# Multiplying the distance kernel by the adjacency mask on the Pool engine, with its own double-buffered load

A Trainium2 kernel in raw Bass, reviewed for correctness before it was run.

## The reference

~~~python
import numpy as np
import jax
import jax.numpy as jnp
def _softmax(x, axis=-1):
    return jax.nn.softmax(x, axis=axis)
def _gelu(x):
    return jax.nn.gelu(x, approximate=True)
def _silu(x):
    return jax.nn.silu(x)
def _sigmoid(x):
    return jax.nn.sigmoid(x)
def _layernorm(x, axis=-1, eps=1e-05):
    m = jnp.mean(x, axis=axis, keepdims=True)
    v = jnp.var(x, axis=axis, keepdims=True)
    return (x - m) / jnp.sqrt(v + eps)
def _scatter_add(tgt, idx, src, axis=0):
    return tgt.at[idx].add(src)
def _segment_sum(src, seg, n):
    return jax.ops.segment_sum(src, seg, n)
kernel_name = 'mk_adj_preln_d2_adj_r2_253ead'
def setup_inputs(seed: int=0):
    np.random.seed(seed)
    _w = jnp.asarray
    def _rec_inputs():
        import jax
        import jax.numpy as jnp
        _gk = jax.random.key(seed)
        x = -0.0002928 + 1 * jax.random.normal(jax.random.fold_in(_gk, 1), (64, 128, 128), jnp.float32)
        _a = jax.random.bernoulli(jax.random.fold_in(_gk, 2), 0.125, (64, 128, 128))
        _a = jnp.logical_or(_a, jnp.swapaxes(_a, -1, -2))
        _a = jnp.logical_or(_a, jnp.eye(128, dtype=bool))
        _af = _a.astype(jnp.float32)
        _af = _af * jax.random.uniform(jax.random.fold_in(_gk, 3), (64, 128, 128), jnp.float32, 0.05, 1)
        adj = _af
        return (x, adj)
    x, adj = _rec_inputs()
    def _L0_gnn_setup():
        import jax, jax.numpy as jnp
        import numpy as np
        B, N, D, H = (8, 1024, 128, 512)
        RMS_EPS = 1e-06
        def _rmsnorm(h, w, eps=RMS_EPS):
            var = jnp.mean(jnp.square(h), axis=-1, keepdims=True)
            return h * jax.lax.rsqrt(var + eps) * w
        key = jax.random.key(seed)
        ks = jax.random.split(key, 5)
        x = jax.random.normal(ks[0], (B, N, D), dtype=jnp.float32)
        adjacency = jax.random.uniform(ks[1], (B, N, N), dtype=jnp.float32)
        epsilon = jnp.zeros((), dtype=jnp.float32)
        W1 = jax.random.normal(ks[2], (D, H), dtype=jnp.float32) * (1.0 / np.sqrt(D))
        b1 = jnp.zeros((H,), dtype=jnp.float32)
        rms_weight = jnp.ones((H,), dtype=jnp.float32)
        W2 = jax.random.normal(ks[3], (H, D), dtype=jnp.float32) * (1.0 / np.sqrt(H))
        b2 = jnp.zeros((D,), dtype=jnp.float32)
        return {'x': x, 'adjacency': adjacency, 'epsilon': epsilon, 'W1': W1, 'b1': b1, 'rms_weight': rms_weight, 'W2': W2, 'b2': b2}
    _L0_gnn_all = _L0_gnn_setup()
    _L0_gnn_in = {k: v for k, v in _L0_gnn_all.items() if k in ('epsilon', 'W1', 'b1', 'rms_weight', 'W2', 'b2')}
    del _L0_gnn_all
    def _L1_gnn_setup():
        import jax, jax.numpy as jnp
        import numpy as np
        from jax import lax
        DIM = 128
        EPS = 1e-05
        def _bn(h, g, b, m, v):
            scale = g / jnp.sqrt(v + EPS)
            return h * scale[None, :, None] + (b - m * scale)[None, :, None]
        def _conv1d(h, w, pad):
            return lax.conv_general_dilated(h, w, window_strides=(1,), padding=[(pad, pad)], dimension_numbers=('NCH', 'OIH', 'NCH'))
        key = jax.random.key(seed)
        ks = jax.random.split(key, 16)
        bs, n, d = (16, 1024, DIM)
        s = 0.05
        return {'x': jax.random.normal(ks[0], (bs, n, d), jnp.float32), 'mask': jnp.ones((bs, n, n), jnp.float32), 'w_se': jax.random.normal(ks[1], (3, d), jnp.float32) * s, 'b_se': jnp.zeros((3,), jnp.float32), 'conv1_w': jax.random.normal(ks[2], (d, d, 1), jnp.float32) * s, 'bn1_g': jnp.ones((d,), jnp.float32), 'bn1_b': jnp.zeros((d,), jnp.float32), 'bn1_m': jnp.zeros((d,), jnp.float32), 'bn1_v': jnp.ones((d,), jnp.float32), 'conv2_w': jax.random.normal(ks[3], (d, d, 17), jnp.float32) * s, 'bn2_g': jnp.ones((d,), jnp.float32), 'bn2_b': jnp.zeros((d,), jnp.float32), 'bn2_m': jnp.zeros((d,), jnp.float32), 'bn2_v': jnp.ones((d,), jnp.float32), 'w_msg': jax.random.normal(ks[4], (d, d), jnp.float32) * s, 'b_msg': jnp.zeros((d,), jnp.float32), 'w_ih': jax.random.normal(ks[5], (3 * d, 2 * d), jnp.float32) * s, 'b_ih': jnp.zeros((3 * d,), jnp.float32), 'w_hh': jax.random.normal(ks[6], (3 * d, d), jnp.float32) * s, 'b_hh': jnp.zeros((3 * d,), jnp.float32)}
    _L1_gnn_all = _L1_gnn_setup()
    _L1_gnn_in = {k: v for k, v in _L1_gnn_all.items() if k in ('w_se', 'b_se', 'conv1_w', 'bn1_g', 'bn1_b', 'bn1_m', 'bn1_v', 'conv2_w', 'bn2_g', 'bn2_b', 'bn2_m', 'bn2_v', 'w_msg', 'b_msg', 'w_ih', 'b_ih', 'w_hh', 'b_hh')}
    del _L1_gnn_all
    return {'x': x, 'adj': adj, 'L0_gnn_epsilon': _L0_gnn_in['epsilon'], 'L0_gnn_W1': _L0_gnn_in['W1'], 'L0_gnn_b1': _L0_gnn_in['b1'], 'L0_gnn_rms_weight': _L0_gnn_in['rms_weight'], 'L0_gnn_W2': _L0_gnn_in['W2'], 'L0_gnn_b2': _L0_gnn_in['b2'], 'L1_gnn_w_se': _L1_gnn_in['w_se'], 'L1_gnn_b_se': _L1_gnn_in['b_se'], 'L1_gnn_conv1_w': _L1_gnn_in['conv1_w'], 'L1_gnn_bn1_g': _L1_gnn_in['bn1_g'], 'L1_gnn_bn1_b': _L1_gnn_in['bn1_b'], 'L1_gnn_bn1_m': _L1_gnn_in['bn1_m'], 'L1_gnn_bn1_v': _L1_gnn_in['bn1_v'], 'L1_gnn_conv2_w': _L1_gnn_in['conv2_w'], 'L1_gnn_bn2_g': _L1_gnn_in['bn2_g'], 'L1_gnn_bn2_b': _L1_gnn_in['bn2_b'], 'L1_gnn_bn2_m': _L1_gnn_in['bn2_m'], 'L1_gnn_bn2_v': _L1_gnn_in['bn2_v'], 'L1_gnn_w_msg': _L1_gnn_in['w_msg'], 'L1_gnn_b_msg': _L1_gnn_in['b_msg'], 'L1_gnn_w_ih': _L1_gnn_in['w_ih'], 'L1_gnn_b_ih': _L1_gnn_in['b_ih'], 'L1_gnn_w_hh': _L1_gnn_in['w_hh'], 'L1_gnn_b_hh': _L1_gnn_in['b_hh']}
def reference(x, adj, L0_gnn_epsilon, L0_gnn_W1, L0_gnn_b1, L0_gnn_rms_weight, L0_gnn_W2, L0_gnn_b2, L1_gnn_w_se, L1_gnn_b_se, L1_gnn_conv1_w, L1_gnn_bn1_g, L1_gnn_bn1_b, L1_gnn_bn1_m, L1_gnn_bn1_v, L1_gnn_conv2_w, L1_gnn_bn2_g, L1_gnn_bn2_b, L1_gnn_bn2_m, L1_gnn_bn2_v, L1_gnn_w_msg, L1_gnn_b_msg, L1_gnn_w_ih, L1_gnn_b_ih, L1_gnn_w_hh, L1_gnn_b_hh):
    import jax
    import jax.numpy as jnp
    def _L0_gnn_ref(x, adjacency, epsilon, W1, b1, rms_weight, W2, b2):
        import jax, jax.numpy as jnp
        import numpy as np
        B, N, D, H = (8, 1024, 128, 512)
        RMS_EPS = 1e-06
        def _rmsnorm(h, w, eps=RMS_EPS):
            var = jnp.mean(jnp.square(h), axis=-1, keepdims=True)
            return h * jax.lax.rsqrt(var + eps) * w
        neighbor_sum = jnp.einsum('bnm,bmd->bnd', adjacency, x)
        agg = epsilon * x + neighbor_sum
        h = jnp.einsum('bnd,dh->bnh', agg, W1) + b1
        h = jax.nn.silu(_rmsnorm(h, rms_weight))
        out = jnp.einsum('bnh,hd->bnd', h, W2) + b2
        return out
    def _L1_gnn_ref(x, mask, w_se, b_se, conv1_w, bn1_g, bn1_b, bn1_m, bn1_v, conv2_w, bn2_g, bn2_b, bn2_m, bn2_v, w_msg, b_msg, w_ih, b_ih, w_hh, b_hh):
        import jax, jax.numpy as jnp
        import numpy as np
        from jax import lax
        DIM = 128
        EPS = 1e-05
        def _bn(h, g, b, m, v):
            scale = g / jnp.sqrt(v + EPS)
            return h * scale[None, :, None] + (b - m * scale)[None, :, None]
        def _conv1d(h, w, pad):
            return lax.conv_general_dilated(h, w, window_strides=(1,), padding=[(pad, pad)], dimension_numbers=('NCH', 'OIH', 'NCH'))
        d = x.shape[-1]
        xc = jnp.transpose(x, (0, 2, 1))
        h = _bn(_conv1d(xc, conv1_w, 0), bn1_g, bn1_b, bn1_m, bn1_v)
        h = jax.nn.relu(h)
        h = _bn(_conv1d(h, conv2_w, 8), bn2_g, bn2_b, bn2_m, bn2_v)
        x_conv = jnp.transpose(jax.nn.relu(h + xc), (0, 2, 1))
        s = x @ w_se.T + b_se
        sq = jnp.sum(s * s, axis=-1)
        dist = sq[:, :, None] + sq[:, None, :] - 2.0 * jnp.einsum('bnd,bmd->bnm', s, s)
        A = jnp.exp(-dist) * mask
        msg = jax.nn.relu(x @ w_msg.T + b_msg)
        x_nmp = jnp.einsum('bnm,bmd->bnd', A, msg)
        x_in = jnp.concatenate([x_conv, x_nmp], axis=-1)
        gi = x_in @ w_ih.T + b_ih
        gh = x @ w_hh.T + b_hh
        gi_r, gi_z, gi_n = (gi[..., :d], gi[..., d:2 * d], gi[..., 2 * d:])
        gh_r, gh_z, gh_n = (gh[..., :d], gh[..., d:2 * d], gh[..., 2 * d:])
        r = jax.nn.sigmoid(gi_r + gh_r)
        z = jax.nn.sigmoid(gi_z + gh_z)
        nn_ = jnp.tanh(gi_n + r * gh_n)
        return (1.0 - z) * nn_ + z * x
    h = jnp.maximum(_layernorm(x, axis=-1), 0.0)
    x = x + _L0_gnn_ref(h, adj, L0_gnn_epsilon, L0_gnn_W1, L0_gnn_b1, L0_gnn_rms_weight, L0_gnn_W2, L0_gnn_b2)
    h = jnp.maximum(_layernorm(x, axis=-1), 0.0)
    x = x + _L1_gnn_ref(h, adj, L1_gnn_w_se, L1_gnn_b_se, L1_gnn_conv1_w, L1_gnn_bn1_g, L1_gnn_bn1_b, L1_gnn_bn1_m, L1_gnn_bn1_v, L1_gnn_conv2_w, L1_gnn_bn2_g, L1_gnn_bn2_b, L1_gnn_bn2_m, L1_gnn_bn2_v, L1_gnn_w_msg, L1_gnn_b_msg, L1_gnn_w_ih, L1_gnn_b_ih, L1_gnn_w_hh, L1_gnn_b_hh)
    return x
_drawn_inputs = setup_inputs
def setup_inputs(seed=0):
    import zlib
    import numpy as np
    out = dict(_drawn_inputs(seed))
    spreads = {'L0_gnn_b1': (0.0, 0.797),
     'L0_gnn_rms_weight': (1.0, 0.2),
     'L0_gnn_b2': (0.0, 0.1),
     'L1_gnn_b_se': (0.0, 0.8),
     'L1_gnn_bn1_g': (1.0, 0.6),
     'L1_gnn_bn1_b': (0.0, 0.462),
     'L1_gnn_bn1_m': (0.0, 0.434),
     'L1_gnn_bn1_v': (1.0, 0.6),
     'L1_gnn_bn2_g': (1.0, 0.6),
     'L1_gnn_bn2_b': (0.0, 0.704),
     'L1_gnn_bn2_m': (0.0, 0.625),
     'L1_gnn_bn2_v': (1.0, 0.6),
     'L1_gnn_b_msg': (0.0, 0.1),
     'L1_gnn_b_ih': (0.0, 0.338),
     'L1_gnn_b_hh': (0.0, 0.483)}
    factors = {}
    for name, (base, spread) in spreads.items():
        noise = np.random.default_rng([zlib.crc32(name.encode()), seed]).standard_normal(out[name].shape)
        drawn = base * np.exp(spread * noise) if base else spread * noise
        out[name] = jnp.asarray(drawn.astype(out[name].dtype))
    for name, factor in factors.items():
        out[name] = (out[name] * factor).astype(out[name].dtype)
    return out
~~~

## The kernel before

This version gave wrong values:

~~~text
output 0 (64, 128, 128): relative error 3.976e-01 (under 2e-2 is asked for); farthest at (24, 106, 80): 7.578577518463135 for 3.7859811782836914
~~~

Parts that the change does not touch are left out, as marked.

~~~python
from contextlib import ExitStack
import numpy as np
import concourse.bass as bass
from concourse import mybir
from concourse.alu_op_type import AluOpType as ALU
F32 = mybir.dt.float32
F32R = mybir.dt.float32r
ACT = mybir.ActivationFunctionType
P = 128
GRAPHS = 64
PER = 4
T = PER * P
NG = GRAPHS // PER
HC = 4
TAPS = 17
HALF = TAPS // 2
PADDED = P + 2
LN_EPS, RMS_EPS, BN_EPS = 1e-5, 1e-6, 1e-5
SEEDS = 3
LOOP_FIRST, LOOP_END = 2, 12
W_COLS = {"w1": HC * P, "conv1": P, "msg": P, "hh": 3 * P, "w2": HC * P, "ih": 6 * P, "conv2": TAPS * P}
W_AT = {}
for _name in W_COLS:
    W_AT[_name] = sum(W_COLS[n] for n in W_AT)
W_TOTAL = sum(W_COLS.values())
V_NAMES = (["b1_0", "b1_1", "b1_2", "b1_3", "rms_0", "rms_1", "rms_2", "rms_3", "b2", "bse",
            "bn1_g", "bn2_g", "bn1_b", "bn2_b", "bn1_m", "bn2_m", "bn1_v", "bn2_v",
            "bih_r", "bih_z", "bih_n", "bhh_r", "bhh_z", "bhh_n"])
V_AT = {n: i for i, n in enumerate(V_NAMES)}
def build(nc, x_nodes, x_feats, adj_t, weights, w_se, vectors, b_msg, epsilon, out):
    with ExitStack() as ctx:
        def sb(name, shape, dt=F32):
            return ctx.enter_context(nc.sbuf_tensor(name, shape, dt))
        def sem(name):
            return ctx.enter_context(nc.semaphore(name))
        w_hi = sb("w_hi", [P, W_TOTAL], F32R)
        w_lo = sb("w_lo", [P, W_TOTAL], F32R)
        RAW = T * 4 + P
        w_raw = sb("w_raw", [P, RAW])
        w_se_sb = sb("w_se_sb", [P, P])
        vec = sb("vec", [P, len(V_NAMES)])
        b_msg_sb = sb("b_msg_sb", [P, PER, P])
        eps_col = sb("eps_col", [P, 1])
        eye = sb("eye", [P, P])
        eps_eye = sb("eps_eye", [P, PER, P])
        ones = sb("ones", [P, P])
        mean_col = sb("mean_col", [P, 1])
        minus_half = sb("minus_half", [P, PER])
        hb_bias = sb("hb_bias", [P, HC])
        bn_scale = sb("bn_scale", [P, 2])
        bn_root = sb("bn_root", [P, 2])
        bn_inv = sb("bn_inv", [P, 2])
        bn_ms = sb("bn_ms", [P, 2])
        bn_bias = sb("bn_bias", [P, 2])
        gate_sum = sb("gate_sum", [P, 2])
        gate_bias = sb("gate_bias", [P, 2])
        x_in = sb("x_in", [P, 2, PER, P])
        adj_in = sb("adj_in", [P, 2, PER, P])
        xT_in = sb("xT_in", [P, 2, T])
        stats1 = sb("stats1", [P, PER, 6])
        moments1 = sb("moments1", [P, PER, 2])
        var1 = sb("var1", [P, PER])
        rstd1 = sb("rstd1", [P, PER])
        shift1 = sb("shift1", [P, PER])
        norm1 = sb("norm1", [P, PER, P])
        h1 = sb("h1", [P, PER, P])
        adj_eps = sb("adj_eps", [P, PER, P])
        agg_hi = sb("agg_hi", [P, T], F32R)
        agg_lo = sb("agg_lo", [P, T], F32R)
        sq = sb("sq", [P, HC, T])
        hb = sb("hb", [P, 2, HC, T])
        ms_eps = sb("ms_eps", [P, PER])
        rms = sb("rms", [P, PER])
        diag = sb("diag", [P, PER, P])
        v = sb("v", [P, 2, T])
        tanh_v = sb("tanh_v", [P, 2, T])
        silu = sb("silu", [P, 2, T])
        silu_hi = sb("silu_hi", [P, HC, T], F32R)
        silu_lo = sb("silu_lo", [P, HC, T], F32R)
        x1 = sb("x1", [P, 2, T])
        stats2 = sb("stats2", [P, PER, 6])
        moments2 = sb("moments2", [P, PER, 2])
        var2 = sb("var2", [P, PER])
        rstd2 = sb("rstd2", [P, PER])
        shift2 = sb("shift2", [P, PER])
        norm2 = sb("norm2", [P, PER, P])
        h2_nodes = sb("h2_nodes", [P, PER, P])
        h2 = sb("h2", [P, 2, T])
        h2_hi = sb("h2_hi", [P, T], F32R)
        h2_lo = sb("h2_lo", [P, T], F32R)
        c1 = sb("c1", [P, PER, P])
        c1_hi = sb("c1_hi", [P, PER, PADDED], F32R)
        c1_lo = sb("c1_lo", [P, PER, PADDED], F32R)
        dist_l = sb("dist_l", [96, T])
        dist_r = sb("dist_r", [96, T])
        kernel_a = sb("kernel_a", [P, PER, P])
        msg = sb("msg", [P, PER, P])
        nmp_hi = sb("nmp_hi", [P, T], F32R)
        nmp_lo = sb("nmp_lo", [P, T], F32R)
        conv_sum = sb("conv_sum", [P, T])
        xc = sb("xc", [P, T])
        xc_hi = sb("xc_hi", [P, T], F32R)
        xc_lo = sb("xc_lo", [P, T], F32R)
        tanh_r = sb("tanh_r", [P, T])
        tanh_z = sb("tanh_z", [P, T])
        gh_n = sb("gh_n", [P, T])
        r_gh = sb("r_gh", [P, T])
        n_in = sb("n_in", [P, T])
        n_gate = sb("n_gate", [P, T])
        h_minus_n = sb("h_minus_n", [P, T])
        x1_plus_n = sb("x1_plus_n", [P, T])
        z_part = sb("z_part", [P, T])
        out_sb = sb("out_sb", [P, T])
        bank = [ctx.enter_context(nc.psum_tensor(f"bank{i}", [P, T], F32)) for i in range(8)]
        conv2_ps = bank[0]
        conv1_ps = agg_ps = dist_ps = x1_nodes_ps = bank[1]
        seed_ps = w2_ps = ms_ps = bank[2]
        msg_ps = nmp_ps = h2_ps = bank[3]
        rms_ps = r_ps = bank[4]
        z_ps, hn_ps, in_ps = bank[5], bank[6], bank[7]
        w1_ps = [bank[3], bank[5], bank[6], bank[7]]
        raw_loaded = [sem(f"raw_loaded{i}") for i in range(3)]
        small_loaded = sem("small_loaded")
        split_hi, split_lo = sem("split_hi"), sem("split_lo")
        const_ready, eye_zeroed, eye_ready = sem("const_ready"), sem("eye_zeroed"), sem("eye_ready")
        prep, root_ready = sem("prep"), sem("root_ready")
        x_loaded = [sem(f"x_loaded{i}") for i in range(2)]
        adj_loaded = [sem(f"adj_loaded{i}") for i in range(2)]
        xT_loaded = [sem(f"xT_loaded{i}") for i in range(2)]
        stats1_ready, moments1_ready, var1_ready = sem("stats1_ready"), sem("moments1_ready"), sem("var1_ready")
        rstd1_ready, shift1_ready, norm1_ready = sem("rstd1_ready"), sem("shift1_ready"), sem("norm1_ready")
        h1_ready, adj_eps_ready = sem("h1_ready"), sem("adj_eps_ready")
        agg_done, agg_hi_ready, agg_lo_ready = sem("agg_done"), sem("agg_hi_ready"), sem("agg_lo_ready")
        w1_done = [sem(f"w1_done{c}") for c in range(HC)]
        sq_ready = [sem(f"sq_ready{c}") for c in range(HC)]
        hb_ready = [sem(f"hb_ready{c}") for c in range(HC)]
        sq_pairs, sq_sum_ready = sem("sq_pairs"), sem("sq_sum_ready")
        ms_done, ms_eps_ready, rms_ready = sem("ms_done"), sem("ms_eps_ready"), sem("rms_ready")
        diag_ready, rms_done = sem("diag_ready"), sem("rms_done")
        v_ready = [sem(f"v_ready{c}") for c in range(HC)]
        tanh_ready = [sem(f"tanh_ready{c}") for c in range(HC)]
        silu_ready = [sem(f"silu_ready{c}") for c in range(HC)]
        silu_hi_ready = [sem(f"silu_hi_ready{c}") for c in range(HC)]
        silu_lo_ready = [sem(f"silu_lo_ready{c}") for c in range(HC)]
        w2_done, x1_ready, x1_nodes_done = sem("w2_done"), sem("x1_ready"), sem("x1_nodes_done")
        stats2_ready, moments2_ready, var2_ready = sem("stats2_ready"), sem("moments2_ready"), sem("var2_ready")
        rstd2_ready, shift2_ready, h2_nodes_ready = sem("rstd2_ready"), sem("shift2_ready"), sem("h2_nodes_ready")
        norm2_ready = sem("norm2_ready")
        h2_done, h2_ready, h2_hi_ready, h2_lo_ready = sem("h2_done"), sem("h2_ready"), sem("h2_hi_ready"), sem("h2_lo_ready")
        conv1_done, c1_ready, c1_hi_ready, c1_lo_ready = sem("conv1_done"), sem("c1_ready"), sem("c1_hi_ready"), sem("c1_lo_ready")
        seed_done, dist_ops_ready, dist_done, a_ready = sem("seed_done"), sem("dist_ops_ready"), sem("dist_done"), sem("a_ready")
        msg_done, msg_sum_ready, msg_ready = sem("msg_done"), sem("msg_sum_ready"), sem("msg_ready")
        nmp_done, nmp_hi_ready, nmp_lo_ready = sem("nmp_done"), sem("nmp_hi_ready"), sem("nmp_lo_ready")
        conv2_done, conv_sum_ready, xc_ready = sem("conv2_done"), sem("conv_sum_ready"), sem("xc_ready")
        xc_hi_ready, xc_lo_ready = sem("xc_hi_ready"), sem("xc_lo_ready")
        r_done, z_done, hn_done, in_done = sem("r_done"), sem("z_done"), sem("hn_done"), sem("in_done")
        tanh_r_ready, tanh_z_ready, gh_n_ready = sem("tanh_r_ready"), sem("tanh_z_ready"), sem("gh_n_ready")
        r_gh_ready, n_in_ready, n_ready = sem("r_gh_ready"), sem("n_in_ready"), sem("n_ready")
        h_minus_n_ready, x1_plus_n_ready = sem("h_minus_n_ready"), sem("x1_plus_n_ready")
        z_part_ready, out_ready, stored = sem("z_part_ready"), sem("out_ready"), sem("stored")
        def need(eng, semaphore, groups):
            if type(groups) is int:
                if groups <= 0:
                    return
                groups = min(groups, NG)
            eng.wait_ge(semaphore, groups)
        def need_load(eng, semaphores, g, parity):
            eng.wait_ge(semaphores[parity], g * 8 + (16 - 8 * parity))
        def steps(eng, step, first=-3, last=NG):
            for t in range(first, LOOP_FIRST):
                step(t, t % 2)
            with eng.Fori(LOOP_FIRST, LOOP_END, 2) as t:
                for k in range(2):
                    step(t + k if k else t, (LOOP_FIRST + k) % 2)
            for t in range(LOOP_END, last + 1):
                step(t, t % 2)
        def has(t, lag):
            return type(t) is not int or 0 <= t + lag < NG
        def w(part, name, block):
            at = W_AT[name] + block * P
            return part[:, at:at + P]
        def bias(name):
            return vec[:, V_AT[name]:V_AT[name] + 1]
        def cols(name, n):
            return vec[:, V_AT[name]:V_AT[name] + n]
        def graph(j):
            return slice(j * P, (j + 1) * P)
        raw_loads = [("w1", "conv1", "msg", "hh", "w2"), ("ih", "conv2a"), ("conv2b",)]
        RAW_CUTS = [0, W_AT["ih"], W_AT["ih"] + 2176, W_TOTAL]
        assert max(b - a for a, b in zip(RAW_CUTS, RAW_CUTS[1:])) <= RAW and len(raw_loads) == 3
        block = ctx.enter_context(nc.Block())
        @block.sync
        def _(sp):
            def load_x(g, parity):
                need(sp, norm1_ready, g - 1)
                sp.dma_start(x_in[:, parity], x_nodes[g]).then_inc(x_loaded[parity], 16)
                need(sp, adj_eps_ready, g - 1)
                sp.dma_start(adj_in[:, parity], adj_t[g]).then_inc(adj_loaded[parity], 16)
            def load_xT(g, parity):
                need(sp, x1_ready, g - 1)
                sp.dma_start(xT_in[:, parity], x_feats[g]).then_inc(xT_loaded[parity], 16)
            def store(g):
                need(sp, out_ready, g + 1)
                sp.dma_start(out[g], out_sb[:]).then_inc(stored, 16)
            def load_raw(i):
                if i:
                    sp.wait_ge(split_hi, i)
                    sp.wait_ge(split_lo, i)
                a, b = RAW_CUTS[i:i + 2]
                sp.dma_start(w_raw[:, 0:b - a], weights[:, a:b]).then_inc(raw_loaded[i], 16)
            sp.dma_start(vec[:], vectors).then_inc(small_loaded, 16)
            sp.dma_start(eps_col[:], epsilon.partition_broadcast(P)).then_inc(small_loaded, 16)
            sp.dma_start(b_msg_sb[:], b_msg.partition_broadcast(P)).then_inc(small_loaded, 16)
            sp.dma_start(w_se_sb[:], w_se).then_inc(small_loaded, 16)
            load_x(0, 0)
            load_raw(0)
            load_x(1, 1)
            load_xT(0, 0)
            load_raw(1)
            load_xT(1, 1)
            load_raw(2)
            def step(t, parity):
                if has(t, 4) and not (type(t) is int and t + 4 < 2):
                    load_x(t + 4, parity)
                if has(t, 2) and not (type(t) is int and t + 2 < 2):
                    load_xT(t + 2, parity)
                if has(t, -1):
                    store(t - 1)
            for t in range(-2, 1):
                step(t, t % 2)
            with sp.Fori(1, 11, 2) as t:
                for k in range(2):
                    step(t + k if k else t, (1 + k) % 2)
            for t in range(11, NG + 1):
                step(t, t % 2)
            sp.wait_ge(stored, 16 * NG)
        @block.tensor
        def _(pe):
            def exact(out_ps, name, block_, hi, lo, first, last):
                nc.tensor.matmul(out_ps, w(w_hi, name, block_), hi, start=first, stop=False)
                nc.tensor.matmul(out_ps, w(w_hi, name, block_), lo, start=False, stop=False)
                return nc.tensor.matmul(out_ps, w(w_lo, name, block_), hi, start=False, stop=last)
            def conv1(g):
                need(pe, h2_hi_ready, g + 1)
                need(pe, h2_lo_ready, g + 1)
                exact(conv1_ps[:], "conv1", 0, h2_hi[:], h2_lo[:], True, True).then_inc(conv1_done, 1)
            def seeds(g):
                need(pe, ms_eps_ready, g + 2)
                need(pe, h2_ready, g + 1)
                h = h2[:, g_parity(g)]
                nc.tensor.matmul(seed_ps[:], w_se_sb[:], h, start=True, stop=True).then_inc(seed_done, 1)
            def messages(g):
                for j in range(PER):
                    ps = msg_ps[:, graph(j)]
                    nc.tensor.matmul(ps, h2_hi[:, graph(j)], w(w_hi, "msg", 0), start=True, stop=False)
                    nc.tensor.matmul(ps, h2_hi[:, graph(j)], w(w_lo, "msg", 0), start=False, stop=False)
                    last = nc.tensor.matmul(ps, h2_lo[:, graph(j)], w(w_hi, "msg", 0), start=False, stop=True)
# ... lines 258 to 277 left out
            def distances(g):
# ... lines 279 to 281 left out
                for j in range(PER):
                    last = nc.tensor.matmul(dist_ps[:, graph(j)], dist_l[:, graph(j)], dist_r[:, graph(j)],
                                            start=True, stop=True)
                last.then_inc(dist_done, 1)
# ... lines 286 to 288 left out
                if part == 0:
                    need(pe, c1_hi_ready, g + 1)
                    need(pe, c1_lo_ready, g + 1)
                    need(pe, conv_sum_ready, g)
                ps = conv2_ps[:].rearrange("p (g n) -> p g n", n=P)
                for k in taps[cuts[part]:cuts[part + 1]]:
                    s = k - HALF
                    a, b = max(0, -s) & ~1, P - (max(0, s) & ~1)
                    o, hi, lo = (ps[:, :, a:b], c1_hi[:, :, a + s + 1:b + s + 1], c1_lo[:, :, a + s + 1:b + s + 1])
                    last = exact(o, "conv2", k, hi, lo, k == taps[0], k == taps[-1])
                if part == 3:
                    last.then_inc(conv2_done, 1)
            def w2(g, c):
                if c == 0:
                    need(pe, dist_ops_ready, g)
                need(pe, silu_hi_ready[c], g + 1)
                need(pe, silu_lo_ready[c], g + 1)
                last = exact(w2_ps[:], "w2", c, silu_hi[:, c], silu_lo[:, c], c == 0, c == HC - 1)
                if c == HC - 1:
                    last.then_inc(w2_done, 1)
            def gather(g):
                need(pe, a_ready, g + 1)
                need(pe, msg_ready, g + 1)
                need(pe, sq_ready[0], g + 3)
                need(pe, hb_ready[0], g + 3)
                for j in range(PER):
                    last = nc.tensor.matmul(nmp_ps[:, graph(j)], msg[:, j], kernel_a[:, j], start=True, stop=True)
                last.then_inc(nmp_done, 1)
            def x1_by_nodes(g, parity):
                need(pe, x1_ready, g + 1)
                need(pe, a_ready, g)
                for j in range(PER):
                    last = nc.tensor.transpose(x1_nodes_ps[:, graph(j)], x1[:, parity, graph(j)], eye[:])
                last.then_inc(x1_nodes_done, 1)
            def mean_squares(g):
                need(pe, sq_sum_ready, g + 1)
                need(pe, x1_ready, g)
                for j in range(PER):
                    last = nc.tensor.matmul(ms_ps[:, j:j + 1], sq[:, 0, graph(j)], mean_col[:], start=True, stop=True)
                last.then_inc(ms_done, 1)
            def h2_by_features(g):
                need(pe, h2_nodes_ready, g + 1)
                need(pe, nmp_hi_ready, g)
                need(pe, nmp_lo_ready, g)
                for j in range(PER):
                    last = nc.tensor.transpose(h2_ps[:, graph(j)], h2_nodes[:, j], eye[:])
                last.then_inc(h2_done, 1)
            def gates_early(g):
                need(pe, nmp_hi_ready, g + 1)
                need(pe, nmp_lo_ready, g + 1)
                need(pe, v_ready[HC - 1], g + 2)
                exact(r_ps[:], "hh", 0, h2_hi[:], h2_lo[:], True, False)
                exact(r_ps[:], "ih", 3, nmp_hi[:], nmp_lo[:], False, False)
                for c in range(1, HC):
                    need(pe, sq_ready[c], g + 3)
                    need(pe, hb_ready[c], g + 3)
                exact(z_ps[:], "hh", 1, h2_hi[:], h2_lo[:], True, False)
                exact(z_ps[:], "ih", 4, nmp_hi[:], nmp_lo[:], False, False)
                exact(hn_ps[:], "hh", 2, h2_hi[:], h2_lo[:], True, True).then_inc(hn_done, 1)
                exact(in_ps[:], "ih", 5, nmp_hi[:], nmp_lo[:], True, False)
            def gates_late(g):
# ... lines 350 to 405 left out
        def _(act):
# ... lines 407 to 414 left out
            def r_and_z(g):
                need(act, r_done, g + 1)
                need(act, r_gh_ready, g)
                nc.scalar.activation(tanh_r[:], r_ps[:], ACT.Tanh, bias=gate_bias[:, 0:1], scale=0.5).then_inc(tanh_r_ready, 1)
                need(act, hn_done, g + 1)
                nc.scalar.activation(gh_n[:], hn_ps[:], ACT.Identity, bias=bias("bhh_n")).then_inc(gh_n_ready, 1)
                need(act, z_done, g + 1)
                need(act, z_part_ready, g)
                nc.scalar.activation(tanh_z[:], z_ps[:], ACT.Tanh, bias=gate_bias[:, 1:2], scale=0.5).then_inc(tanh_z_ready, 1)
            def n_of(g):
                need(act, n_in_ready, g + 1)
# ... lines 426 to 428 left out
            def conv1_relu(g):
                need(act, conv1_done, g + 1)
                need(act, c1_hi_ready, g)
                need(act, c1_lo_ready, g)
                nc.scalar.activation(c1[:].rearrange("p g n -> p (g n)"), conv1_ps[:], ACT.Relu, bias=bn_bias[:, 0:1],
                                     scale=bn_scale[:, 0:1]).then_inc(c1_ready, 1)
            def distance_operands(g):
                need(act, seed_done, g + 1)
                need(act, dist_done, g)
                nc.scalar.activation(dist_l[0:32], seed_ps[0:32], ACT.Identity, bias=bias("bse")[0:32])
                nc.scalar.activation(dist_r[0:32], seed_ps[0:32], ACT.Identity, bias=bias("bse")[0:32])
                nc.scalar.activation(dist_l[32:64], seed_ps[32:64], ACT.Square, bias=bias("bse")[32:64])
                nc.scalar.activation(dist_r[64:96], seed_ps[64:96], ACT.Square, bias=bias("bse")[64:96]).then_inc(dist_ops_ready, 1)
            def aggregate_high(g):
                need(act, agg_done, g + 1)
                need(act, w1_done[HC - 1], g)
                nc.scalar.copy(agg_hi[:], agg_ps[:]).then_inc(agg_hi_ready, 1)
            def silu_tanh(g):
                for c in range(HC):
                    need(act, v_ready[c], g + 1)
                    need(act, silu_ready[(c + 2) % HC], g + (1 if c >= 2 else 0))
                    nc.scalar.activation(tanh_v[:, c % 2], v[:, c % 2], ACT.Tanh).then_inc(tanh_ready[c], 1)
            def hidden(g, parity):
                for c in range(HC):
                    need(act, w1_done[c], g + 1)
                    if c == 0:
                        need(act, ms_done, g)
                        need(act, v_ready[HC - 1], g - 1)
                    nc.scalar.activation(sq[:, c], w1_ps[c][:], ACT.Square, bias=bias(f"b1_{c}")).then_inc(sq_ready[c], 1)
                    nc.scalar.activation(hb[:, parity, c], w1_ps[c][:], ACT.Identity, bias=hb_bias[:, c:c + 1],
                                         scale=bias(f"rms_{c}")).then_inc(hb_ready[c], 1)
            def exponential(g):
                need(act, dist_done, g + 1)
                need(act, nmp_done, g)
                nc.scalar.activation(kernel_a[:].rearrange("p g n -> p (g n)"), dist_ps[:], ACT.Exp, scale=2.0).then_inc(a_ready, 1)
            def gathered_high(g):
                need(act, nmp_done, g + 1)
                need(act, in_done, g)
                nc.scalar.copy(nmp_hi[:], nmp_ps[:]).then_inc(nmp_hi_ready, 1)
            def h2_full(g, parity):
                need(act, h2_done, g + 1)
                need(act, h_minus_n_ready, g - 1)
                nc.scalar.copy(h2[:, parity], h2_ps[:]).then_inc(h2_ready, 1)
            def step(t, parity):
                if has(t, -1):
                    r_and_z(t - 1)
                if has(t, 0):
                    conv1_relu(t)
                if has(t, -1):
                    n_of(t - 1)
                if has(t, 0):
                    distance_operands(t)
                if has(t, 2):
                    aggregate_high(t + 2)
                if type(t) is int and t == -2:
                    split_high(1)
                if has(t, 1):
                    silu_tanh(t + 1)
                if type(t) is int and t == -1:
                    split_high(2)
                if has(t, 2):
                    hidden(t + 2, parity)
                if has(t, 0):
                    exponential(t)
                    gathered_high(t)
# ... lines 494 to 497 left out
        def _(dve):
# ... lines 499 to 512 left out
            chained(nc.vector.tensor_scalar(bn_root[:], cols("bn1_v", 2), BN_EPS, None, ALU.add))
            chained(nc.vector.tensor_scalar(cols("rms_0", HC), cols("rms_0", HC), 0.5, None, ALU.mult))
            chained(nc.vector.tensor_tensor(hb_bias[:], cols("b1_0", HC), cols("rms_0", HC), ALU.mult))
            chained(nc.vector.tensor_tensor(gate_sum[:], cols("bih_r", 2), cols("bhh_r", 2), ALU.add))
            chained(nc.vector.tensor_scalar(gate_bias[:], gate_sum[:], 0.5, None, ALU.mult))
            dve.wait_ge(root_ready, 1)
            chained(nc.vector.reciprocal(bn_inv[:], bn_root[:]))
            chained(nc.vector.tensor_tensor(bn_scale[:], bn_inv[:], cols("bn1_g", 2), ALU.mult))
            chained(nc.vector.tensor_tensor(bn_ms[:], bn_scale[:], cols("bn1_m", 2), ALU.mult))
            chained(nc.vector.tensor_tensor(bn_bias[:], cols("bn1_b", 2), bn_ms[:], ALU.subtract))
            def split_low(i):
# ... lines 524 to 527 left out
            def reset_and_input(g):
                need(dve, tanh_r_ready, g + 1)
                need(dve, gh_n_ready, g + 1)
                need(dve, n_in_ready, g)
                nc.vector.scalar_tensor_tensor(r_gh[:], tanh_r[:], 1.0, gh_n[:], ALU.add, ALU.mult).then_inc(r_gh_ready, 1)
                need(dve, r_gh_ready, g + 1)
                need(dve, in_done, g + 1)
                need(dve, n_ready, g)
                nc.vector.scalar_tensor_tensor(n_in[:], r_gh[:], 0.5, in_ps[:], ALU.mult, ALU.add).then_inc(n_in_ready, 1)
            def conv1_split(g):
                need(dve, c1_ready, g + 1)
# ... lines 539 to 543 left out
            def message_relu(g):
                need(dve, msg_done, g + 1)
                need(dve, nmp_done, g)
                nc.vector.tensor_tensor(msg[:], msg_ps[:].rearrange("p (g n) -> p g n", n=P), b_msg_sb[:],
                                        ALU.add).then_inc(msg_sum_ready, 1)
# ... lines 549 to 553 left out
            def v_of(g, parity, c):
# ... lines 555 to 557 left out
                need(dve, silu_ready[(c + 2) % HC], g + (1 if c >= 2 else 0))
                nc.vector.tensor_tensor(v[:, c % 2], rms_ps[:], hb[:, parity, c], ALU.mult).then_inc(v_ready[c], 1)
            def silu_of(g, c):
                need(dve, tanh_ready[c], g + 1)
                need(dve, silu_lo_ready[(c + 2) % HC], g + (1 if c >= 2 else 0))
                nc.vector.scalar_tensor_tensor(silu[:, c % 2], tanh_v[:, c % 2], 1.0, v[:, c % 2], ALU.add,
                                               ALU.mult).then_inc(silu_ready[c], 1)
                need(dve, silu_ready[c], g + 1)
                need(dve, w2_done, g)
                nc.vector.tensor_copy(silu_hi[:, c], silu[:, c % 2]).then_inc(silu_hi_ready[c], 1)
            def state(g):
                need(dve, h_minus_n_ready, g + 1)
                need(dve, tanh_z_ready, g + 1)
                need(dve, out_ready, g)
                nc.vector.scalar_tensor_tensor(z_part[:], tanh_z[:], 1.0, h_minus_n[:], ALU.add, ALU.mult).then_inc(z_part_ready, 1)
                need(dve, z_part_ready, g + 1)
                need(dve, x1_plus_n_ready, g + 1)
                dve.wait_ge(stored, g * 16) if type(g) is not int or g > 0 else None
                nc.vector.scalar_tensor_tensor(out_sb[:], z_part[:], 0.5, x1_plus_n[:], ALU.mult, ALU.add).then_inc(out_ready, 1)
            def layernorm1_stats(g, parity):
                need_load(dve, x_loaded, g, parity)
                for j in range(PER):
                    last = nc.vector.bn_stats(stats1[:, j], x_in[:, parity, j])
# ... lines 581 to 590 left out
            def layernorm1_apply(g, parity):
                need(dve, rstd1_ready, g + 1)
                nc.vector.scalar_tensor_tensor(shift1[:], moments1[:, :, 0], -1.0, rstd1[:], ALU.mult, ALU.mult).then_inc(shift1_ready, 1)
                need(dve, shift1_ready, g + 1)
                need(dve, h1_ready, g)
                for j in range(PER):
                    last = nc.vector.tensor_scalar(norm1[:, j], x_in[:, parity, j], rstd1[:, j:j + 1], shift1[:, j:j + 1],
                                                   ALU.mult, ALU.add)
                last.then_inc(norm1_ready, 1)
                need(dve, norm1_ready, g + 1)
# ... lines 601 to 605 left out
            def residual1(g, parity):
                need(dve, w2_done, g + 1)
                need_load(dve, xT_loaded, g, parity)
                need(dve, x1_plus_n_ready, g - 1)
                nc.vector.scalar_tensor_tensor(x1[:, parity], w2_ps[:], bias("b2"), xT_in[:, parity], ALU.add,
# ... lines 611 to 629 left out
            def layernorm2_apply(g):
                need(dve, rstd2_ready, g + 1)
                nc.vector.scalar_tensor_tensor(shift2[:], moments2[:, :, 0], -1.0, rstd2[:], ALU.mult, ALU.mult).then_inc(shift2_ready, 1)
                need(dve, shift2_ready, g + 1)
                need(dve, h2_done, g)
                for j in range(PER):
                    last = nc.vector.tensor_scalar(norm2[:, j], x1_nodes_ps[:, graph(j)], rstd2[:, j:j + 1],
                                                   shift2[:, j:j + 1], ALU.mult, ALU.add)
                last.then_inc(norm2_ready, 1)
                need(dve, norm2_ready, g + 1)
                nc.vector.tensor_scalar(h2_nodes[:], norm2[:], 0.0, None, ALU.max).then_inc(h2_nodes_ready, 1)
            def rms_diagonal(g):
                need(dve, rms_ready, g + 1)
                need(dve, rms_done, g)
                for j in range(PER):
                    last = nc.vector.tensor_scalar(diag[:, j], eye[:], rms[:, j:j + 1], None, ALU.mult)
                last.then_inc(diag_ready, 1)
            def conv2_relu(g, parity):
                need(dve, conv2_done, g + 1)
                need(dve, h2_ready, g + 1)
                need(dve, xc_ready, g)
                nc.vector.scalar_tensor_tensor(conv_sum[:], conv2_ps[:], bn_scale[:, 1:2], h2[:, parity], ALU.mult,
                                               ALU.add).then_inc(conv_sum_ready, 1)
                need(dve, conv_sum_ready, g + 1)
# ... lines 654 to 714 left out
            steps(dve, step)
        @block.gpsimd
        def _(pool):
            nc.gpsimd.memset(eye[:], 0.0).then_inc(eye_zeroed, 1)
            pool.wait_ge(eye_zeroed, 1)
            nc.gpsimd.affine_select(out=eye[:], in_=eye[:], compare_op=ALU.not_equal, fill=1.0, base=0,
                                    pattern=[[-1, P]], channel_multiplier=1).then_inc(eye_ready, 1)
            pool.wait_ge(eye_ready, 1)
            pool.wait_ge(small_loaded, 64)
            for j in range(PER):
                last = nc.gpsimd.tensor_scalar(eps_eye[:, j], eye[:], eps_col[:, 0:1], None, ALU.mult)
            last.then_inc(eye_zeroed, 1)
            pool.wait_ge(eye_zeroed, 2)
            pool.wait_ge(const_ready, 1)
            def blend_inputs(g, parity):
                need(pool, n_ready, g + 1)
                need(pool, z_part_ready, g)
                nc.gpsimd.tensor_tensor(h_minus_n[:], h2[:, parity], n_gate[:], ALU.subtract).then_inc(h_minus_n_ready, 1)
                need(pool, out_ready, g)
                nc.gpsimd.tensor_tensor(x1_plus_n[:], x1[:, parity], n_gate[:], ALU.add).then_inc(x1_plus_n_ready, 1)
            def silu_low(g):
                for c in range(HC):
                    need(pool, silu_hi_ready[c], g + 1)
                    nc.gpsimd.tensor_tensor(silu_lo[:, c], silu[:, c % 2], silu_hi[:, c].bitcast(F32),
                                            ALU.subtract).then_inc(silu_lo_ready[c], 1)
            def square_sum(g):
                need(pool, sq_ready[1], g + 1)
                nc.gpsimd.tensor_tensor(sq[:, 0], sq[:, 0], sq[:, 1], ALU.add)
                need(pool, sq_ready[3], g + 1)
                nc.gpsimd.tensor_tensor(sq[:, 2], sq[:, 2], sq[:, 3], ALU.add).then_inc(sq_pairs, 1)
                need(pool, sq_pairs, g + 1)
                nc.gpsimd.tensor_tensor(sq[:, 0], sq[:, 0], sq[:, 2], ALU.add).then_inc(sq_sum_ready, 1)
            def rstd1_of(g):
                need(pool, var1_ready, g + 1)
                need(pool, norm1_ready, g)
                nc.gpsimd.tensor_tensor(rstd1[:], var1[:], minus_half[:], ALU.pow).then_inc(rstd1_ready, 1)
            def adjacency_eps(g, parity):
                need_load(pool, adj_loaded, g, parity)
                need(pool, agg_done, g)
                nc.gpsimd.tensor_tensor(adj_eps[:], adj_in[:, parity], eps_eye[:], ALU.add).then_inc(adj_eps_ready, 1)
            def rms_of(g):
                need(pool, ms_eps_ready, g + 1)
                need(pool, diag_ready, g)
                nc.gpsimd.tensor_tensor(rms[:], ms_eps[:], minus_half[:], ALU.pow).then_inc(rms_ready, 1)
            def rstd2_of(g):
                need(pool, var2_ready, g + 1)
                need(pool, h2_nodes_ready, g)
                nc.gpsimd.tensor_tensor(rstd2[:], var2[:], minus_half[:], ALU.pow).then_inc(rstd2_ready, 1)
            def step(t, parity):
                if has(t, -1):
                    blend_inputs(t - 1, 1 - parity)
                if has(t, 1):
                    silu_low(t + 1)
                if has(t, 3):
                    rstd1_of(t + 3)
                if has(t, 2):
                    square_sum(t + 2)
                if has(t, 3):
                    adjacency_eps(t + 3, 1 - parity)
                if has(t, 2):
                    rms_of(t + 2)
                if has(t, 1):
                    rstd2_of(t + 1)
            steps(pool, step)
def kernel(x, adj, **p):
    import concourse.bacc as bacc
    from concourse.bass_utils import run_bass_kernel_spmd
    def grouped(a, order):
        a = np.asarray(a).reshape(NG, PER, P, P).transpose(0, *(1 + k for k in order))
        return np.ascontiguousarray(a.reshape(NG, P, T))
    arr = {k: np.asarray(a) for k, a in p.items()}
    g1 = lambda name: arr["L1_gnn_" + name]
    parts = {
        "w1": arr["L0_gnn_W1"],
        "conv1": g1("conv1_w")[:, :, 0].T,
        "msg": g1("w_msg").T,
        "hh": g1("w_hh").T,
        "w2": arr["L0_gnn_W2"].reshape(HC, P, P).transpose(1, 0, 2).reshape(P, HC * P),
        "ih": g1("w_ih").reshape(3 * P, 2, P).transpose(2, 1, 0).reshape(P, 6 * P),
        "conv2": g1("conv2_w").transpose(1, 2, 0).reshape(P, TAPS * P),
    }
    weights = np.concatenate([parts[n] for n in W_COLS], axis=1)
    w_se = np.zeros((P, P), np.float32)
    bse = np.zeros(P, np.float32)
    for q in range(3):
        w_se[:, 32 * q:32 * q + SEEDS] = g1("w_se").T
        bse[32 * q:32 * q + SEEDS] = g1("b_se")
    vectors = {"bse": bse, "b2": arr["L0_gnn_b2"]}
# ... lines 803 to 811 left out
    inputs = {
        "x_nodes": grouped(x, (1, 0, 2)),
        "x_feats": grouped(x, (2, 0, 1)),
        "adj_t": grouped(adj, (2, 0, 1)),
        "weights": np.ascontiguousarray(weights),
        "w_se": w_se,
        "vectors": np.ascontiguousarray(np.stack([vectors[n] for n in V_NAMES], axis=1)),
        "b_msg": np.ascontiguousarray(np.tile(g1("b_msg"), PER)),
# ... lines 820 to 822 left out
    args = [nc.dram_tensor(n, a.shape, mybir.dt.from_np(a.dtype), kind="ExternalInput").ap() for n, a in inputs.items()]
    out = nc.dram_tensor("out", (NG, P, T), F32, kind="ExternalOutput").ap()
# ... lines 825 to 829 left out
~~~

## The change

The second layer's message matrix is `exp(-dist) * mask`, with the adjacency as the mask, and this version adds that product. Sync loads `adj_t[g]` a second time into a two-slot `mask_in`. The Scalar engine writes the exponential to a new `exp_dist`, and the Pool engine multiplies the two into `kernel_a` for the gather matmul. A new semaphore `exp_ready` marks the PSUM read, and `a_ready` now marks the masked product.

~~~diff
--- before.py
+++ after.py
@@ -56,8 +56,9 @@
         gate_bias = sb("gate_bias", [P, 2])
         x_in = sb("x_in", [P, 2, PER, P])
         adj_in = sb("adj_in", [P, 2, PER, P])
         xT_in = sb("xT_in", [P, 2, T])
+        mask_in = sb("mask_in", [P, 2, PER, P])
         stats1 = sb("stats1", [P, PER, 6])
         moments1 = sb("moments1", [P, PER, 2])
         var1 = sb("var1", [P, PER])
         rstd1 = sb("rstd1", [P, PER])
@@ -92,8 +93,9 @@
         c1_hi = sb("c1_hi", [P, PER, PADDED], F32R)
         c1_lo = sb("c1_lo", [P, PER, PADDED], F32R)
         dist_l = sb("dist_l", [96, T])
         dist_r = sb("dist_r", [96, T])
+        exp_dist = sb("exp_dist", [P, PER, P])
         kernel_a = sb("kernel_a", [P, PER, P])
         msg = sb("msg", [P, PER, P])
         nmp_hi = sb("nmp_hi", [P, T], F32R)
         nmp_lo = sb("nmp_lo", [P, T], F32R)
@@ -126,8 +128,9 @@
         prep, root_ready = sem("prep"), sem("root_ready")
         x_loaded = [sem(f"x_loaded{i}") for i in range(2)]
         adj_loaded = [sem(f"adj_loaded{i}") for i in range(2)]
         xT_loaded = [sem(f"xT_loaded{i}") for i in range(2)]
+        mask_loaded = [sem(f"mask_loaded{i}") for i in range(2)]
         stats1_ready, moments1_ready, var1_ready = sem("stats1_ready"), sem("moments1_ready"), sem("var1_ready")
         rstd1_ready, shift1_ready, norm1_ready = sem("rstd1_ready"), sem("shift1_ready"), sem("norm1_ready")
         h1_ready, adj_eps_ready = sem("h1_ready"), sem("adj_eps_ready")
         agg_done, agg_hi_ready, agg_lo_ready = sem("agg_done"), sem("agg_hi_ready"), sem("agg_lo_ready")
@@ -148,8 +151,9 @@
         norm2_ready = sem("norm2_ready")
         h2_done, h2_ready, h2_hi_ready, h2_lo_ready = sem("h2_done"), sem("h2_ready"), sem("h2_hi_ready"), sem("h2_lo_ready")
         conv1_done, c1_ready, c1_hi_ready, c1_lo_ready = sem("conv1_done"), sem("c1_ready"), sem("c1_hi_ready"), sem("c1_lo_ready")
         seed_done, dist_ops_ready, dist_done, a_ready = sem("seed_done"), sem("dist_ops_ready"), sem("dist_done"), sem("a_ready")
+        exp_ready = sem("exp_ready")
         msg_done, msg_sum_ready, msg_ready = sem("msg_done"), sem("msg_sum_ready"), sem("msg_ready")
         nmp_done, nmp_hi_ready, nmp_lo_ready = sem("nmp_done"), sem("nmp_hi_ready"), sem("nmp_lo_ready")
         conv2_done, conv_sum_ready, xc_ready = sem("conv2_done"), sem("conv_sum_ready"), sem("xc_ready")
         xc_hi_ready, xc_lo_ready = sem("xc_hi_ready"), sem("xc_lo_ready")
@@ -198,8 +202,11 @@
                 sp.dma_start(adj_in[:, parity], adj_t[g]).then_inc(adj_loaded[parity], 16)
             def load_xT(g, parity):
                 need(sp, x1_ready, g - 1)
                 sp.dma_start(xT_in[:, parity], x_feats[g]).then_inc(xT_loaded[parity], 16)
+            def load_mask(g, parity):
+                need(sp, a_ready, g - 1)
+                sp.dma_start(mask_in[:, parity], adj_t[g]).then_inc(mask_loaded[parity], 16)
             def store(g):
                 need(sp, out_ready, g + 1)
                 sp.dma_start(out[g], out_sb[:]).then_inc(stored, 16)
             def load_raw(i):
@@ -223,8 +230,10 @@
                 if has(t, 4) and not (type(t) is int and t + 4 < 2):
                     load_x(t + 4, parity)
                 if has(t, 2) and not (type(t) is int and t + 2 < 2):
                     load_xT(t + 2, parity)
+                if has(t, 1):
+                    load_mask(t + 1, 1 - parity)
                 if has(t, -1):
                     store(t - 1)
             for t in range(-2, 1):
                 step(t, t % 2)
@@ -315,9 +324,9 @@
                     last = nc.tensor.matmul(nmp_ps[:, graph(j)], msg[:, j], kernel_a[:, j], start=True, stop=True)
                 last.then_inc(nmp_done, 1)
             def x1_by_nodes(g, parity):
                 need(pe, x1_ready, g + 1)
-                need(pe, a_ready, g)
+                need(pe, exp_ready, g)
                 for j in range(PER):
                     last = nc.tensor.transpose(x1_nodes_ps[:, graph(j)], x1[:, parity, graph(j)], eye[:])
                 last.then_inc(x1_nodes_done, 1)
             def mean_squares(g):
@@ -458,10 +467,10 @@
                     nc.scalar.activation(hb[:, parity, c], w1_ps[c][:], ACT.Identity, bias=hb_bias[:, c:c + 1],
                                          scale=bias(f"rms_{c}")).then_inc(hb_ready[c], 1)
             def exponential(g):
                 need(act, dist_done, g + 1)
-                need(act, nmp_done, g)
-                nc.scalar.activation(kernel_a[:].rearrange("p g n -> p (g n)"), dist_ps[:], ACT.Exp, scale=2.0).then_inc(a_ready, 1)
+                need(act, a_ready, g)
+                nc.scalar.activation(exp_dist[:].rearrange("p g n -> p (g n)"), dist_ps[:], ACT.Exp, scale=2.0).then_inc(exp_ready, 1)
             def gathered_high(g):
                 need(act, nmp_done, g + 1)
                 need(act, in_done, g)
                 nc.scalar.copy(nmp_hi[:], nmp_ps[:]).then_inc(nmp_hi_ready, 1)
@@ -751,8 +760,13 @@
             def adjacency_eps(g, parity):
                 need_load(pool, adj_loaded, g, parity)
                 need(pool, agg_done, g)
                 nc.gpsimd.tensor_tensor(adj_eps[:], adj_in[:, parity], eps_eye[:], ALU.add).then_inc(adj_eps_ready, 1)
+            def masked(g, parity):
+                need(pool, exp_ready, g + 1)
+                need_load(pool, mask_loaded, g, parity)
+                need(pool, nmp_done, g)
+                nc.gpsimd.tensor_tensor(kernel_a[:], exp_dist[:], mask_in[:, parity], ALU.mult).then_inc(a_ready, 1)
             def rms_of(g):
                 need(pool, ms_eps_ready, g + 1)
                 need(pool, diag_ready, g)
                 nc.gpsimd.tensor_tensor(rms[:], ms_eps[:], minus_half[:], ALU.pow).then_inc(rms_ready, 1)
@@ -768,8 +782,10 @@
                 if has(t, 3):
                     rstd1_of(t + 3)
                 if has(t, 2):
                     square_sum(t + 2)
+                if has(t, 0):
+                    masked(t, parity)
                 if has(t, 3):
                     adjacency_eps(t + 3, 1 - parity)
                 if has(t, 2):
                     rms_of(t + 2)
~~~

## The check

The check is the build for the chip, then a run in the instruction-level simulator with its race detector on. The run must end, and the outputs must be finite and agree with the reference within bounds. The ways it can end:

A. it passes
B. a data race: two accesses to the same memory (SBUF, PSUM or DRAM) that nothing orders, a PSUM bank conflict among them
C. a semaphore race: a wait that different increments can meet, or an increment or clear that is not ordered with a wait and can change what the wait sees
D. deadlock or hang: instructions wait on each other for ever, whether the build finds the cycle, the simulator stops, or the run times out
E. NaN or inf turns up in an output or on the way
F. wrong values: finite, but they differ from the reference by more than the check allows
G. a read of memory that was never written or still holds another tile's data, or an access out of bounds
H. the build refuses the kernel: no space, an operand or instruction that the hardware rules do not allow, or a check of the builder such as low-precision accumulation
I. the chip stops the program with an error

## The review, before the run

**Mask orientation.** `gather` contracts `msg[:, j]` with `kernel_a[:, j]` over partitions. So `kernel_a[m, j, n]` must hold `A[n, m]`. `grouped(adj, (2, 0, 1))` yields `[g, m, j, n] = adj[n, m]`, which matches. The exponential is symmetric, so only the mask's orientation matters. The rest of the visible algebra agrees with the reference: tanh-form SiLU and sigmoids, batch-norm folding, conv taps, `ih` blocks and the final blend. The missing mask explains the earlier error.

**`mask_in`.** Sync writes it and Pool reads it.
- At step t the load is `load_mask(t + 1, 1 - parity)`. Graph group 0 goes to slot 0 at t=-1, 1 to slot 1 at t=0, and 2 to slot 0 at t=1. The last is 15, at t=14.
- Pool reads slot t%2. `need_load` asks for 16 at g=0 and g=1, then 32 at g=2 and g=3, matching one 16-increment per load per slot.
- Reuse: `need(sp, a_ready, g - 1)` means group g-2, the last reader of that slot, is finished. The increment for g+2 is therefore issued only after the wait for g was met, so no two loads share a wait.

**`exp_dist`.** ACT writes it and Pool reads it after `need(pool, exp_ready, g + 1)`. ACT overwrites it only after `need(act, a_ready, g)`, that is, after the previous product.

**`kernel_a`.** Pool writes it after `need(pool, nmp_done, g)`, so the previous gather has finished reading. PE reads it after `need(pe, a_ready, g + 1)`.

**Bank 1.** `x1_by_nodes` overwrites the distances, and its wait is now `need(pe, exp_ready, g)`. ACT's read of the bank ends there, so this equals the old protection. The `nmp_done` wait dropped from `exponential(t)` loses nothing, because `gathered_high(t-1)`, earlier in ACT's queue, already waited for the same count. `gather` keeps its own waits on `sq_ready[0]` and `hb_ready[0]` for bank 3.

**Deadlock.** This deserves the least trust, since the PE and DVE step orders are not shown. `masked(t)` now holds up `adjacency_eps(t+3)`, `rms_of(t+2)` and `rstd2_of(t+1)` until `exponential(t)` has run.
- `rstd2_of(t+1)` already needed `x1_by_nodes(t+1)`, hence that exponential.
- `rms_of(t+2)` feeds `rms_ps`, which shares bank 4 with `r_ps` of group t. Its broadcast cannot precede the distances of t.
- `adjacency_eps(t+3)` feeds an aggregation that bank 1 sharing and ACT's order place in step t+1.
- Ahead of `masked(t)` in Pool are `blend_inputs(t-1)`, `silu_low(t+1)`, `rstd1_of(t+3)` and `square_sum(t+2)`. `n_of(t-1)`, `silu_tanh(t+1)` and `hidden(t+2)` all precede `exponential(t)` on ACT. The DVE feeds for `silu_hi` and `var1` appear to come before any DVE work that needs the gather.
- Sync: `load_mask(t+1)` waits for `masked(t-1)`, and `load_x(t+4)` in the same step already waits for `adjacency_eps(t+2)`, which follows it in Pool. The mask for t is issued in step t-1, before `store(t-2)`.

**Loop edges.** At t=-1 and t=0 the integer waits vanish. Inside Sync's loop, t runs 1 to 10, with wait values 1 to 10. Pool's loop covers 2 to 11 and the tail ends at group 15. Increments of `exp_ready` and `a_ready` total 16 each.

**Space and legality.** By count, SBUF rises from about 189 to about 195 KiB per partition. The Trainium skill's SBUF page leaves about 208 KiB on trn2 after the descriptor scratch. About 118 semaphores are named, out of the 256 on the core, of which some are reserved. The Pool instruction touches only SBUF; its three operands share `[P, PER, P]` and the form already used for `adj_eps`. The DMA has the same shapes as the `adj_in` load.

**Numerics.** The product is fp32 of finite values, and both `mask_in` slots are fully written before they are read.

Chances: A 0.86, B 0.02, C 0.01, D 0.04, E 0.01, F 0.03, G 0.01, H 0.02, I 0.00.
Forecast: A

## The result

The version passed the check.

## Why

**What the two runs decide.** The earlier version fed `gather` the bare exponential and failed with "relative error 3.976e-01 (under 2e-2 is asked for)". The change adds only the mask product and what it needs, and the version passes. The missing `* mask` of the reference therefore accounts for the excess error. The slips named below are not run.

**Orientation.** `nc.tensor.matmul(nmp_ps[:, graph(j)], msg[:, j], kernel_a[:, j], start=True, stop=True)` contracts over partitions, so partition m and column n must hold `A[n, m]`. `"adj_t": grouped(adj, (2, 0, 1))` puts `adj[n, m]` there. The reference makes the pattern symmetric and then multiplies by independent uniform draws, so the values are not symmetric. A mask with rows and columns swapped would have given finite wrong values.

**Slots and counts of `mask_in`.** Sync calls `load_mask(t + 1, 1 - parity)` and Pool calls `masked(t, parity)`, so group g uses slot g mod 2 on both sides. `need_load` waits for `g * 8 + (16 - 8 * parity)`: 16 for groups 0 and 1, 32 for groups 2 and 3, and 128 for group 15, whose slot has then had eight loads. Passing `parity` to `load_mask` would have put the data in the other slot.

**Reuse of a mask slot.** `need(sp, a_ready, g - 1)` holds the load of group g until the product of group g-2, the slot's last reader, has finished. In Sync's loop t starts at 1, so the first real wait is for 1, before group 2 is loaded.

In code order, Sync issues the load for g in step g-1, and Pool's `masked(g)` stands in step g. With `g + 1` in that wait, Sync would wait for a product that itself waits for the load.

**`exp_dist` and `kernel_a`.** The old wait `need(act, nmp_done, g)` guarded `kernel_a` while the Scalar engine wrote it. The writer is now Pool, and the same wait stands in `masked`. The Scalar engine's new output is guarded by `need(act, a_ready, g)`: the previous product has read `exp_dist`. In the printed Scalar order `gathered_high(g - 1)`, which waits for `nmp_done` at g, comes before `exponential(g)`, and that gather itself waited for the product of g-1. Both orders therefore also follow without these two waits, which state each guard at the writer.

**Bank 1.** `x1_by_nodes` overwrites the distances and now has `need(pe, exp_ready, g)`. The Scalar engine's read of `dist_ps` ends at `exp_ready`, so the wait marks the end of the last PSUM access. `gather` needs the product and keeps `need(pe, a_ready, g + 1)`.

**Order on Pool.** `masked(t)` stands before `adjacency_eps(t + 3)`, `rms_of(t + 2)` and `rstd2_of(t + 1)`. Each now waits behind the exponential of t.
- `rstd2_of(t + 1)` depends on `x1_by_nodes(t + 1)`, which already waited for that exponential.
- `rms_of(t + 2)` leads to a broadcast into bank 4. `gates_early(t)` uses that bank after `need(pe, v_ready[HC - 1], g + 2)`, which covers the `v_of` calls up to group t+1 and not t+2, so the broadcast for t+2 has to come later.

The run ended, so no cycle exists in the built program.

**Space.** `mask_in` adds 4 KiB and `exp_dist` 2 KiB per partition, and the build accepted them.

**Not settled.** The step orders of the Tensor and Vector engines are left out, so the absence of a cycle rests on the run and not on a full reading. Which of the other added waits are strictly needed is also open: in most steps `load_x` already waits for a later Pool instruction.

## On a chip

The simulator pass leaves the chip's accuracy open. It also leaves time open: `masked` is a two-input product on Pool, and the skill's GPSIMD page measures that kind at about half the Vector engine's rate. No run on a chip is shown.

## The review in hindsight

The forecast was right. What decided it was following each guard to the access it protects after the writer changed. The review placed the `nmp_done` wait with the new writer of `kernel_a`, gave `exp_dist` its own guard through `a_ready`, and saw that bank 1 is free at `exp_ready`.

The orientation check was the other deciding step, since a wrong orientation would not show as a race. It stated "only the mask's orientation matters" without adding why the mask is not symmetric. The reference answers that: the uniform draw comes after the symmetrisation.

Its deadlock argument was partly inference ("appear to come before any DVE work that needs the gather"). It named that as the place of least trust, with the PE and DVE orders not at hand. The run closed it.

The reason given for the dropped wait in `exponential` was true and enough. A second reason is that the Scalar engine no longer writes `kernel_a`.

## What to carry to other kernels

When a stage is split in two on different engines, list what the old semaphore protected and give each purpose its own wait: the end of the PSUM read, the reuse of the new intermediate, and the reuse of the final buffer. For a double-buffered load, work the slot and the wait value for the first three groups and the last one. For a matrix used as a matmul operand, check which index lies on the partitions, above all when its pattern looks symmetric but its values are not.
